# A change to a kernel

A Trainium2 kernel in raw Bass. Each change is traced through the code before it is run; then its result is given, and at the end why.

## The inputs

From the reference program:

~~~python
kernel_name = 'mk_hybrid_d1_jaxref_r8_7b8462'
~~~

The reference program's inputs, by name, type and shape:

~~~text
L0_attn_a_x: float32 [2, 1024, 128]
L0_attn_a_Wq: float32 [128, 1024]
L0_attn_a_Wkv: float32 [128, 128]
L0_attn_a_Wout: float32 [1024, 128]
L0_attn_a_bout: float32 [128]
L0_attn_a_rel_emb: float32 [32, 16]
L0_attn_b_qkv_w: float32 [128, 384]
L0_attn_b_qkv_b: float32 [384]
L0_attn_b_w1_write: float32 [128, 64]
L0_attn_b_w2_write: float32 [128, 64]
L0_attn_b_w1_read: float32 [128, 64]
L0_attn_b_w2_read: float32 [128, 64]
L0_attn_b_kv_geo_w: float32 [128, 256]
L0_attn_b_out_w: float32 [128, 128]
L0_attn_b_out_b: float32 [128]
L0_attn_b_kv_gate: float32 []
L0_attn_b_mem_scale: float32 [16]
L0_attn_b_decay_logits: float32 [16]
L0_ffn_router_w: float32 [128, 8]
L0_ffn_w1: float32 [8, 128, 512]
L0_ffn_b1: float32 [8, 512]
L0_ffn_w2: float32 [8, 512, 128]
L0_ffn_b2: float32 [8, 128]
~~~

## The kernel

This version passes the check below. Parts that the changes do not touch are left out, as marked.

~~~python
import numpy as np
import concourse.bass as bass
from concourse import mybir
from contextlib import ExitStack
F32 = mybir.dt.float32
F32R = mybir.dt.float32r
BF16 = mybir.dt.bfloat16
I32 = mybir.dt.int32
ALU = mybir.AluOpType
ACT = mybir.ActivationFunctionType
AX = mybir.AxisListType
P = 128
BATCH, SEQ, D = 2, 1024, 128
TOK = BATCH * SEQ
TILES = TOK // P
# ... lines 16 to 22 stand in the diff
BUCKETS, MAX_DIST = 32, 128
BIAS_W = 2 * P
BIAS_M = P + BIAS_W - 1
B_HEADS, B_DH = 16, 8
GRP = 4
REP = P // (GRP * B_DH)
PAIRS = 21
ROWS = 7 * B_HEADS
E, F, CAP = 8, 512, TOK // 8
FB = F // P
SLOTS = E * CAP
DW = D + 4
class Chain:
    def __init__(self, eng, sem):
        self.eng, self.sem, self.n = eng, sem, 0
# ... lines 38 to 41 left out
class Phase:
    def __init__(self, nc, name):
        self.nc, self.name = nc, name
    def __enter__(self):
        self.ctx, self.used = ExitStack(), []
        return self
    def sem(self, name):
        sem = self.ctx.enter_context(self.nc.semaphore(f"{self.name}_{name}"))
        self.used.append(sem)
        return sem
    def psum(self, name, shape):
        return self.ctx.enter_context(self.nc.psum_tensor(f"{self.name}_{name}", shape, F32))
    def sb(self, name, shape, dt=F32):
        return self.ctx.enter_context(self.nc.sbuf_tensor(f"{self.name}_{name}", shape, dt))
    def block(self):
        return self.ctx.enter_context(self.nc.Block())
    def __exit__(self, *a):
        out = self.ctx.__exit__(*a)
        runs = []
        for n in sorted(sem.num for sem in self.used):
            if runs and runs[-1].stop == n:
                runs[-1] = range(runs[-1].start, n + 1)
            else:
                runs.append(range(n, n + 1))
        for run in runs:
            self.nc.sync.sem_clear(run)
        return out
# ... lines 69 to 83 left out
def wide(x):
    return x.unsqueeze(2).to_broadcast([P, BLK, E])
def count_places(nc, route, c, out):
    nc.tensor.matmul(out, route.upper[:, :], chunk(route.mask_bf, c), start=True, stop=False)
    for i in range(c * BLK):
        nc.tensor.matmul(out, route.ones_bf[:, :], route.mask_bf[:, i:i + 1, :].to_broadcast([P, BLK, E]), start=False, stop=False)
# ... lines 90 to 96 stand in the diff
        var, rank, best, mask, mask_bf, ex = route.var, route.rank, route.best, route.mask, route.mask_bf, route.ex
        kept, row, m1, m2, m3, m4, found, slot = route.kept, route.row, route.m1, route.m2, route.m3, route.m4, route.found, route.slot
        dev = ph.sb("dev", [P, TILES])
        bank = [ph.psum(f"bank{i}", [P, BANK]) for i in range(NC)]
        logit = [ph.psum(f"logit{i}", [P, BANK // E, E]) for i in range(2)]
        count = [ph.psum(f"count{i}", [P, BANK // E, E]) for i in range(2)]
# ... lines 103 to 108 stand in the diff
        def nth(c):
            return c - first + 1
        @block.tensor
        def _(pe):
            def turn(c):
                for j in range(BLK):
                    i = c * BLK + j
                    pe.wait_ge(xn_ready, i - first * BLK + 1)
                    ins = nc.tensor.transpose(bank[c][:, j * P:(j + 1) * P], xn[:, i, 0:D], ident[:, :])
                ins.then_inc(turned, 1)
# ... lines 119 to 129 left out
            if first == 0:
                turn(0)
                logits(0)
                counts(0)
                turn(1)
                for c in range(1, NC):
                    logits(c)
                    if c + 1 < NC:
# ... lines 138 to 146 stand in the diff
        def _(act):
            def deviation(k):
                act.wait_ge(var_ready, k + 1)
                rows = slice(parts[k].start, parts[k].stop)
                nc.scalar.activation(dev[:, rows], var[:, rows], ACT.Sqrt).then_inc(dev_ready, 1)
            def copy(c):
                act.wait_ge(turned, nth(c))
                b, at = c // (QT // BLK), 1 + (c % (QT // BLK)) * BANK
                nc.scalar.activation(xnT[:, b, at:at + BANK], bank[c][:, :], ACT.Copy).then_inc(copied, 1)
# ... lines 156 to 161 stand in the diff
            copy(first)
            if not first:
                deviation(1)
            for c in CHUNKS:
                if c > first:
# ... lines 167 to 169 left out
        def _(dve):
            link = Chain(dve, chain)
            def variance(k):
                for i in parts[k]:
                    ins = nc.vector.bn_aggr(route.moments[:, i, :], stats[:, i, :])
                link(ins)
                rows = slice(parts[k].start, parts[k].stop)
                nc.vector.tensor_scalar(var[:, rows], route.rstd[:, rows], EPS, None, ALU.add).then_inc(var_ready, 1)
# ... lines 178 to 200 left out
            def place(c):
                here = count[c % 2][:, 0:BLK, :]
                dve.wait_ge(counted, nth(c))
                nc.vector.scalar_tensor_tensor(chunk(kept, c), here, float(CAP), chunk(mask, c), ALU.is_le, ALU.mult)
                link(nc.vector.tensor_tensor(chunk(row, c), here, chunk(route.spare_e, c), ALU.subtract))
# ... lines 206 to 211 stand in the diff
                normal(0)
                variance(1)
# ... lines 214 to 220 left out
                for c in range(1, NC):
                    choose(c)
# ... lines 223 to 231 stand in the diff
                    choose(c)
                    weigh(c)
                    place(c)
# ... lines 235 to 241 stand in the diff
def send_tiles(nc, tiles, route, xe_dram, sent):
    for i in tiles:
        nc.gpsimd.indirect_dma_start(out=xe_dram[:, :], out_offset=bass.IndirectOffsetOnAxis(ap=route.slot[:, i:i + 1], axis=0),
                                     in_=route.rows[:, i, :], in_offset=None).then_inc(sent, 16)
def attention_a(nc, name, xnT, wq, KH, KL, Vd, bias_near, woa, X, stats, ident, raw_0, QS_0, bias_loaded, biased, copies, beside):
    HS = 8
    SETS = BATCH * A_HEADS // HS
    GROUPS = SETS * QT
    UNITS = GROUPS * HS
    RING, SLOTS_S, RUN = 4, 3, 3
# ... lines 252 to 295 left out
    with Phase(nc, name) as ph:
        score = [ph.psum(f"score{i}", [P, 2 * BANK]) for i in range(2)]
        bank = [ph.psum(f"slot{i}", [P, BANK]) for i in range(SLOTS_S)]
# ... lines 299 to 312 left out
        summed, scaled, added = (ph.sem(n) for n in ("summed", "scaled", "added"))
        block = ph.block()
# ... lines 315 to 328 left out
        def _(pe):
# ... lines 330 to 359 left out
            def turn(g, i, half):
                dst = open_slot(slot["ab"[half], (g, i)])
                if i == 0:
                    pe.wait_ge(exp_done, (g + 1) * HS)
                for jj in range(BLK):
                    ins = nc.tensor.transpose(dst[:, jj * P:(jj + 1) * P], probs(g)[:, 2 * jj + half, i * P:(i + 1) * P], ident[:, :])
                ins.then_inc(slot_filled, 1)
# ... lines 367 to 384 left out
            def project(g):
                b, s = place(g)
                dst = open_slot(slot["y", g])
                pe.wait_ge(scaled, g + 1)
                if g == 0:
                    pe.wait_ge(biased, 1)
                for jj in range(BLK):
                    ins = nc.tensor.matmul(dst[:, 0:P], OT[g % 2][:, jj * P:(jj + 1) * P], woa[:, s * BLK + jj, :],
                                           start=jj == 0, stop=jj == BLK - 1)
                ins.then_inc(slot_filled, 1)
# ... lines 395 to 414 left out
        def _(dve):
# ... lines 416 to 447 left out
            def scale_sums(g):
                dve.wait_ge(summed, steps_before[g + 1])
# ... lines 450 to 453 left out
            def add(g):
# ... lines 455 to 459 left out
                if s:
                    dve.wait_ge(added, g // QT * QT - QT + tile(g) + 1)
                x = X[:, b * QT + tile(g), :]
                nc.vector.tensor_tensor(x, x, bank[u % SLOTS_S][:, 0:P], ALU.add).then_inc(added, 1)
                if s:
                    dve.wait_ge(added, g + 1)
# ... lines 466 to 479 left out
        def _(act):
            def copy_queries(g):
# ... lines 482 to 485 left out
                nc.scalar.activation(raw[g % 2][:, :], bank[u % SLOTS_S][:, :], ACT.Copy, scale=scale).then_inc(copied, 1)
            def high_queries(g, half):
# ... lines 488 to 491 left out
                nc.scalar.activation(QS[g % 2][half].rearrange("p j q -> p (j q)")[own, :], raw[g % 2][own, :], ACT.Copy).then_inc(high_done, 1)
# ... lines 493 to 501 left out
            def move(g, i):
                k, u = step_no[g, i], slot["a", (g, i)]
                act.wait_ge(slot_filled, u + 1)
                if k >= RING:
                    act.wait_ge(summed, k - RING + 1)
                nc.scalar.activation(pts[0][k % RING][:, :], bank[u % SLOTS_S][:, :], ACT.Copy).then_inc(moved_a, 1)
            def spread_rows(g):
# ... lines 509 to 512 left out
                nc.scalar.activation(R[g % 2][:, :], bank[u % SLOTS_S][:, :], ACT.Copy).then_inc(spread, 1)
            for g, j in TICKS:
# ... lines 515 to 517 left out
                if 0 < g <= GROUPS:
# ... lines 519 to 522 left out
                if g + 1 < GROUPS and j == QAT:
                    copy_queries(g + 1)
# ... lines 525 to 531 stand in the diff
                for half in range(2):
                    pool.wait_ge(high_done, 2 * (g - 1) + half + 1)
# ... lines 534 to 547 left out
            for g in range(GROUPS):
                widen(g)
                if g + 2 < GROUPS:
                    pool.wait_ge(widened, g + 1)
                    split_queries(g + 2)
                if g == 0:
                    copies(pool, "weights")
                if g == 2:
# ... lines 556 to 562 stand in the diff
    T_STEPS = tuple((c, kt) for c in range(SEQ // BANK) for kt in range((c + 1) * HALF))
    PER = len(S_STEPS)
    GROUPS = BATCH * NG
    STEPS = GROUPS * PER
    LAG = 10
    VW = V9.shape[-1]
    RING, SLOTS_S = 4, 3
# ... lines 570 to 612 left out
    with Phase(nc, name) as ph:
        st = ph.psum("st", [P, GRP, BANK])
        bank = [ph.psum(f"slot{i}", [P, BANK]) for i in range(SLOTS_S)]
# ... lines 616 to 629 left out
        oT = [xnT[:, 1, 1 + i * BANK:1 + (i + 1) * BANK] for i in range(2)]
        half, slope = ph.sb("half", [P, QT]), ph.sb("slope", [P, QT])
        x_biased, oT_ready, summed, var_ready, guessed = (ph.sem(n) for n in ("x_biased", "oT_ready", "summed", "var_ready", "guessed"))
        xn_ready, xnT_ready, ranked, exped, marked, placed, chain = (ph.sem(n) for n in ("xn_ready", "xnT_ready", "ranked", "exped", "marked", "placed", "chain"))
        freed_by = {"ot": oT_ready, "y": summed, "xt": xnT_ready, "logit": ranked, "count": placed}
        block = ph.block()
# ... lines 636 to 651 left out
        def _(pe):
# ... lines 653 to 660 left out
            def project(c):
                dst = open_slot(slot["y", c])
                pe.wait_ge(oT_ready, c + 1)
                for j in range(BLK):
                    ins = nc.tensor.matmul(dst[:, j * P:(j + 1) * P], oT[c][:, j * P:(j + 1) * P], w_out[:, :], start=True, stop=True)
                ins.then_inc(slot_filled, 1)
# ... lines 667 to 680 left out
            beside = {"ot": turn_out, "y": project, "xt": turn_normal, "logit": logits, "count": counts}
# ... lines 682 to 728 left out
            def turn(u, blocks):
                dst = open_slot(u)
                for j in range(HALF):
                    ins = nc.tensor.transpose(dst[:, j * P:(j + 1) * P], blocks[:, j, :], ident[:, :])
                ins.then_inc(slot_filled, 1)
# ... lines 734 to 761 left out
        def _(dve):
# ... lines 763 to 814 left out
            def add_out(c):
                u = slot["y", c]
                dve.wait_ge(slot_filled, u + 1)
                dve.wait_ge(x_biased, 1)
                x = X[:, c * BLK:(c + 1) * BLK, :]
                nc.vector.tensor_tensor(x, x, bank[u % SLOTS_S][:, :].rearrange("p (j d) -> p j d", j=BLK), ALU.add).then_inc(summed, 1)
                dve.wait_ge(summed, c + 1)
                for i in range(c * BLK, (c + 1) * BLK):
                    ins = nc.vector.bn_stats(stats[:, i, :], X[:, i, :])
                link(ins)
            def variance():
                for i in range(QT):
                    ins = nc.vector.bn_aggr(route.moments[:, i, :], stats[:, i, :])
                link(ins)
                nc.vector.memset(half[:, :], -0.5)
                nc.vector.tensor_scalar(route.token[:, :], route.spare[:, :], -(SLOTS + 1.0), None, ALU.add)
                nc.vector.tensor_scalar(route.var[:, 0:QT], route.rstd[:, 0:QT], EPS, None, ALU.add).then_inc(var_ready, 1)
# ... lines 832 to 894 left out
        def _(act):
# ... lines 896 to 902 left out
            for n in range(0, STEPS + 1):
# ... lines 904 to 906 left out
                if n >= 1 and ends_chunk(n - 1):
# ... lines 908 to 911 left out
                    nc.scalar.activation(OT[i % 2][:, :], pv[:, :], ACT.Copy).then_inc(out_ready, 1)
                for kind, c in BESIDE.get(n, ()):
                    if kind in ("ot", "xt"):
                        u = slot[kind, c]
                        act.wait_ge(slot_filled, u + 1)
                        dst = oT[c][:, :] if kind == "ot" else xnT[:, 0, 1 + c * BANK:1 + (c + 1) * BANK]
                        nc.scalar.activation(dst, bank[u % SLOTS_S][:, :], ACT.Copy).then_inc(freed_by[kind], 1)
# ... lines 919 to 924 stand in the diff
                b, g = j // QT // NG, j // QT % NG
# ... lines 926 to 929 left out
                nc.gpsimd.tensor_tensor(alone[j % RING][:, :, :], QS4[:, g, at:at + P].bitcast(F32).unsqueeze(1).to_broadcast([P, GRP, P]),
                                        hmask.unsqueeze(2).to_broadcast([P, GRP, P]), ALU.mult).then_inc(q_alone, 1)
            made = 0
            for n in range(-LAG, STEPS):
# ... lines 934 to 937 left out
                if n in (0, PER):
                    bias_out(n // PER).then_inc(x_biased, 1)
# ... lines 940 to 942 left out
                if n >= 0 and on_diagonal(n):
                    c, kt, lo = t_part(n)
                    for pair in range(2):
                        pool.wait_ge(exp_done, 2 * n + pair + 1)
# ... lines 947 to 993 stand in the diff
    ident = col["ident"]
    lo, hi = COLS["bucket"]
    with Phase(nc, "open") as ph:
        stats, mv = ph.sb("stats", [P, TILES, 6]), ph.sb("mv", [P, TILES, 2])
        var, dev, rstd = ph.sb("var", [P, TILES]), ph.sb("dev", [P, TILES]), ph.sb("rstd", [P, TILES])
        g_ps = ph.psum("g", [P, BANK])
        bank = [ph.psum(f"bank{i}", [P, BANK]) for i in range(2)]
# ... lines 1001 to 1004 left out
        x_loaded = [ph.sem(f"x_loaded{b}") for b in range(BATCH)]
        zeroed, g_done, g_ready, g_stored = (ph.sem(n) for n in ("zeroed", "g_done", "g_ready", "g_stored"))
        chain, var_ready, dev_ready = ph.sem("chain"), ph.sem("var_ready"), ph.sem("dev_ready")
        xn_ready, turned, copied = ph.sem("xn_ready"), ph.sem("turned"), ph.sem("copied")
# ... lines 1009 to 1011 left out
        block = ph.block()
        def tiles(b):
            return slice(b * QT, (b + 1) * QT)
        @block.sync
        def _(sp):
            sp.dma_start(tab[0:BUCKETS + 1, lo:hi], t["table"][0:BUCKETS + 1, lo:hi]).then_inc(buckets_loaded, 16)
            sp.dma_start(rel[0:BUCKETS, :], t["rel_emb"]).then_inc(buckets_loaded, 16)
            sp.dma_start(X[:, tiles(0), :], t["x"].rearrange("b (t p) d -> p (b t) d", p=P)[:, tiles(0), :]).then_inc(x_loaded[0], 16)
            sp.dma_start(ident, t["table"][:, 0:P]).then_inc(ident_loaded, 16)
            for i in range(2):
                sp.dma_start(wkv[:, i, :, :], bass.AP(tensor=t["Wkv"].tensor, offset=i * A_DH, ap=[[2 * A_DH, P], [0, 2], [1, A_DH]])
                             ).then_inc(wkv_loaded, 16)
            sp.dma_start(X[:, tiles(1), :], t["x"].rearrange("b (t p) d -> p (b t) d", p=P)[:, tiles(1), :]).then_inc(x_loaded[1], 16)
            sp.wait_ge(g_ready, 1)
            sp.dma_start(by_dist_dram[:, :], g_sb[:, :]).then_inc(g_stored, 16)
            sp.dma_start(wqa[:, :], t["Wq"]).then_inc(wq_loaded, 16)
            sp.wait_ge(g_stored, 16)
            expand(sp, 0)
            sp.dma_start(tab[:, P:lo], t["table"][:, P:lo]).then_inc(rest_loaded, 16)
            sp.wait_ge(expanded[0], 16)
            load_bias(sp, 0)
            expand(sp, 1)
        @block.gpsimd
        def _(pool):
            nc.gpsimd.memset(bias_near[:, :, 0:BANK - BIAS_W], 0.0).then_inc(q_low, 1)
            for half in range(2):
                pool.wait_ge(q_low, half + 1)
                pool.wait_ge(q_high, half + 1)
                q, own, other = QS[half].rearrange("p j q -> p (j q)"), OWN[half], OWN[1 - half]
                nc.gpsimd.tensor_tensor(q[other, :], raw[own, :], q[own, :].bitcast(F32), ALU.subtract).then_inc(q_low, 1)
            pool.wait_ge(q_low, 3)
        @block.tensor
        def _(pe):
            def turn(c):
                if c >= 2:
                    pe.wait_ge(copied, c - 1)
                for j in range(BLK):
                    i = c * BLK + j
                    pe.wait_ge(xn_ready, i + 1)
                    ins = nc.tensor.transpose(bank[c % 2][:, j * P:(j + 1) * P], xn[:, i, 0:D], ident[:, :])
                ins.then_inc(turned, 1)
# ... lines 1053 to 1089 left out
        def _(act):
            def deviation(b):
                act.wait_ge(var_ready, b + 1)
                nc.scalar.activation(dev[:, tiles(b)], var[:, tiles(b)], ACT.Sqrt).then_inc(dev_ready, 1)
            def copy(c):
                act.wait_ge(turned, c + 1)
                b, at = c // 2, 1 + (c % 2) * BANK
                nc.scalar.activation(xnT[:, b, at:at + BANK], bank[c % 2][:, :], ACT.Copy).then_inc(copied, 1)
            def move_keys(c):
                act.wait_ge(k_done, c + 1)
                nc.scalar.activation(KH[:, c * BANK:(c + 1) * BANK], kp[c % 2][:, :], ACT.Copy).then_inc(high, 1)
            def copy_queries():
                act.wait_ge(q_done, 1)
                nc.scalar.activation(raw[:, :], q_ps[:, :], ACT.Copy, scale=-(A_DH ** -0.5)).then_inc(q_copied, 1)
            def high_queries(half):
                own = OWN[half]
                act.wait_ge(q_copied, 1)
                nc.scalar.activation(QS[half].rearrange("p j q -> p (j q)")[own, :], raw[own, :], ACT.Copy).then_inc(q_high, 1)
# ... lines 1108 to 1121 left out
        def _(dve):
            link = Chain(dve, chain)
            def statistics(b):
# ... lines 1125 to 1131 left out
                nc.vector.tensor_scalar(var[:, tiles(b)], mv[:, tiles(b), 1], EPS, None, ALU.add).then_inc(var_ready, 1)
# ... lines 1133 to 1161 left out
            for c in range(1, NC):
                low_keys(c)
                move_values(c)
            dve.wait_ge(rest_loaded, 16)
            nc.vector.tensor_copy(upper_bf[:, :], col["upper"])
# ... lines 1167 to 1173 stand in the diff
        xen = [ph.sb(f"xen{i}", [P, 2, D]) for i in range(RING)]
        xeT = [ph.sb(f"xeT{i}", [P, CAP]) for i in range(RING)]
        hT = [ph.sb(f"hT{i}", [P, FB, CAP]) for i in range(RING)]
        ye = [ph.sb(f"ye{i}", [P, 2, D]) for i in range(RING)]
        t_ps = [ph.psum(f"t{i}", [P, BANK])[:, 0:CAP] for i in range(RING)]
        h_ps = [ph.psum(f"h{i}", [P, 2, CAP]) for i in range(2 * RING)]
        y_ps = [ph.psum(f"y{c}", [P, BANK])[:, 0:D] for c in range(2)]
        normed, turned, xeT_ready, h_done = ph.sem("normed"), ph.sem("turned"), ph.sem("xeT_ready"), ph.sem("h_done")
        relu_act, relu_dve, y_done, biased, ye_ready = (ph.sem(n) for n in ("relu_act", "relu_dve", "y_done", "biased", "ye_ready"))
        xe_ready = [ph.sem(f"xe_ready{e}") for e in range(E)]
        returned = [ph.sem(f"returned{i}") for i in range(RING)]
# ... lines 1185 to 1204 stand in the diff
                fetch(sp)
        @block.tensor
        def _(pe):
            def turn(e):
                if e >= RING:
                    pe.wait_ge(xeT_ready, e - RING + 1)
                for c in range(2):
                    pe.wait_ge(normed, 2 * e + c + 1)
                    ins = nc.tensor.transpose(t_ps[e % RING][:, c * P:(c + 1) * P], xen[e % RING][:, c, :], ident[:, :])
                ins.then_inc(turned, 1)
            def first(e):
                pe.wait_ge(xeT_ready, e + 1)
                pe.wait_ge(weights[e], 48)
# ... lines 1218 to 1225 left out
            def second(e):
                pe.wait_ge(relu_act, e + 1)
                pe.wait_ge(relu_dve, e + 1)
                for c in range(2):
# ... lines 1230 to 1234 left out
                    ins.then_inc(y_done, 1)
# ... lines 1236 to 1245 left out
        def _(act):
            def copy(e):
                act.wait_ge(turned, e + 1)
                if e >= RING:
                    act.wait_ge(h_done, 2 * (e - RING) + 2)
                nc.scalar.activation(xeT[e % RING][:, :], t_ps[e % RING][:, :], ACT.Copy).then_inc(xeT_ready, 1)
            def relu(e):
                act.wait_ge(h_done, 2 * e + 1)
                if e >= RING:
                    act.wait_ge(y_done, 2 * (e - RING + 1))
# ... lines 1256 to 1267 left out
        def _(dve):
            def normal(e):
                dve.wait_ge(xe_ready[e], 16)
                if e >= RING:
                    dve.wait_ge(turned, e - RING + 1)
# ... lines 1273 to 1302 left out
def value_blocks(room):
    return room[:, 0:TILES * B_HEADS * 32].rearrange("p (t h d) -> p t h d", t=TILES, h=B_HEADS)
def geometry(nc, X, fetched, stats, xn, xnT, w_geo, sel, decay_logits, scale_row, kv_gate, gate, ident, constants, w_q, q_bias, q_scale, QS4,
# ... lines 1306 to 1308 left out
    NB = 6
    with Phase(nc, "geo") as ph:
# ... lines 1311 to 1322 left out
        V9 = value_blocks(room)
# ... lines 1324 to 1326 left out
        bank = [ph.psum(f"bank{i}", [P, BANK]) for i in range(NB)]
# ... lines 1328 to 1331 left out
        turned, used = ph.sem("turned"), ph.sem("used")
        summed, inverted, scaled_read = ph.sem("summed"), ph.sem("inverted"), ph.sem("scaled_read")
# ... lines 1334 to 1340 left out
        NC = TILES // BLK
        zeroed, shifted, q_done, q_ready = ph.sem("zeroed"), ph.sem("shifted"), ph.sem("q_done"), ph.sem("q_ready")
        NG, NK = H // GRP, 3
# ... lines 1344 to 1358 left out
        block = ph.block()
# ... lines 1360 to 1363 left out
        def _(pool):
# ... lines 1365 to 1396 left out
        def _(pe):
            def turn(c):
                if c >= 2:
                    pe.wait_ge(copied, c - 1)
                for j in range(BLK):
                    i = c * BLK + j
                    pe.wait_ge(xn_ready, i + 1)
                    ins = nc.tensor.transpose(turns[c % 2][:, j * P:(j + 1) * P], xn[:, i, 0:D], ident[:, :])
                ins.then_inc(x_turned, 1)
            def project(u):
                if u % 2 == 0:
                    pe.wait_ge(copied, u // 2 + 1)
                if u >= NB:
                    pe.wait_ge(g_moved, u - NB + 1)
                out = bank[u % NB]
                for j in range(2):
                    i, o = 2 * u + j, j * 16 * H
                    b, at = i // QT, (i % QT) * P
                    nc.tensor.matmul(out[:, o:o + 64], xnT[:, b, at:at + P], w_geo[:, 0:64], start=True, stop=True)
                    ins = nc.tensor.matmul(out[:, o + 64:o + 256], xnT[:, b, 1 + at:1 + at + P], w_geo[:, 64:256], start=True, stop=True)
                ins.then_inc(g_done, 1)
# ... lines 1418 to 1580 left out
        def _(dve):
# ... lines 1582 to 1586 left out
            def variance(b):
                for i in range(b * QT, (b + 1) * QT):
                    ins = nc.vector.bn_aggr(mv[:, i, :], stats[:, i, :])
                link(ins)
                tiles = slice(b * QT, (b + 1) * QT)
                nc.vector.tensor_scalar(var[:, tiles], mv[:, tiles, 1], EPS, None, ALU.add).then_inc(var_ready, 1)
            def inverse(b):
                tiles = slice(b * QT, (b + 1) * QT)
# ... lines 1595 to 1600 left out
            def cross(b, halves):
# ... lines 1602 to 1611 left out
                first, second = (x[:, n, :, :].rearrange("p (f w t) c h -> p f w (t c h)", w=2, t=QT // 2) for x in (T1, T2))
# ... lines 1613 to 1799 left out
def build(nc, t, out):
    ctx = ExitStack()
    with ctx:
        def sb(name, shape, dt=F32):
            return ctx.enter_context(nc.sbuf_tensor(name, shape, dt))
        def dram(name, shape):
            return nc.dram_tensor(name, shape, F32, kind="Internal")
        rows, xn, xnT = sb("rows", [P, TILES, DW]), sb("xn", [P, TILES, DW]), sb("xnT", [P, BATCH, SEQ + 1])
        X = rows[:, :, 0:D]
        tab = sb("tab", [P, TABLE_W])
        col = {k: tab[:, lo:hi] for k, (lo, hi) in COLS.items()}
        ident = col["ident"]
# ... lines 1812 to 1814 left out
        router, b1T = sb("router", [P, E]), sb("b1T", [P, FB, E])
# ... lines 1816 to 1818 left out
        wob, boutb = sb("wob", [P, 1, D]), sb("boutb", [P, D])
        kv_gate, scale_row, decay = sb("kv_gate", [P, 1]), sb("scale_row", [P, B_HEADS]), sb("decay", [P, 1])
        slot = sb("slot", [P, TILES], I32)
# ... lines 1822 to 1828 stand in the diff
        KH, KL = (attn.enter_context(nc.sbuf_tensor(n, [P, TOK], F32R)) for n in ("KH", "KL"))
        Vd = attn.enter_context(nc.sbuf_tensor("Vd", [P, TILES, P], F32))
        wqa = attn.enter_context(nc.sbuf_tensor("wqa", [P, A_HEADS * A_DH], F32))
        bias_near = attn.enter_context(nc.sbuf_tensor("bias_near", [P, A_HEADS, BANK], F32))
        ph = attn.enter_context(Phase(nc, "setup"))
# ... lines 1834 to 1836 left out
        wq_loaded, bias_loaded = ph.sem("wq_loaded"), [ph.sem(f"bias_loaded{i}") for i in range(2)]
# ... lines 1838 to 1843 stand in the diff
            sp.dma_start(bias_dram[:, :].rearrange("(h p) w -> h p w", p=P)[heads_of(i)],
                         bass.AP(tensor=by_dist_dram, offset=heads_of(i).start * BIAS_M + P - 1,
                                 ap=[[BIAS_M, A_HEADS // 2], [-1, P], [1, BIAS_W]])).then_inc(expanded[i], 16)
# ... lines 1847 to 1853 stand in the diff
                sp.dma_start(bouta[:, :], row(t["bout"], D)).then_inc(out_loaded, 16)
                for dst, src in (
                    [(router[:, :], t["router_w"]), (qkvw[:, :], t["qkv_w"]), (geow[:, :], t["kv_geo_w"]),
                     (k_bias[:, :], row(t["qkv_b"], D, D)), (wob[:, 0, :], t["out_w"]), (boutb[:, :], row(t["out_b"], D)),
                     (kv_gate[:, :], bass.AP(tensor=t["kv_gate"].tensor, offset=0, ap=[[0, P], [1, 1]])),
                     (scale_row[:, :], row(t["mem_scale"], B_HEADS))]
                    + [(w_geo[:, i, :], t[k]) for i, k in enumerate(("w1_write", "w1_read", "w2_write", "w2_read"))]
# ... lines 1861 to 1870 left out
                for f in range(FB):
                    sp.dma_start(b1T[:, f, :], t["b1"][:, f * P:(f + 1) * P].rearrange("e p -> p e"), allow_slow_non_contiguous=True).then_inc(small, 16)
                sp.wait_ge(expanded[1], 16)
                load_bias(sp, 1)
# ... lines 1875 to 1880 stand in the diff
        def copies(pool, what, b=None):
            if what == "clear":
                nc.gpsimd.memset(xn[:, :, 0:D], 0.0).then_inc(cleared, 1)
                pool.wait_ge(cleared, 1)
            elif what == "bias":
                pool.wait_ge(out_loaded, 32)
                mine = X[:, b * QT:(b + 1) * QT, :]
                nc.gpsimd.tensor_tensor(mine, mine, bouta[:, :].unsqueeze(1).to_broadcast([P, QT, D]), ALU.add).then_inc(biased, 1)
# ... lines 1889 to 1903 left out
        raw_0 = attn.enter_context(nc.sbuf_tensor("raw_0", [P, BANK], F32))
        QS_0 = [attn.enter_context(nc.sbuf_tensor(f"QS_0{c}", [P, BLK, P], F32R)) for c in "ab"]
        opening(nc, t, X, rows[:, :, D].bitcast(I32), xn, xnT, tab, col, wkv, rel, g_sb, by_dist_dram, bias_near, upper_bf, ones_bf, KH, KL, Vd, wqa, raw_0, QS_0,
# ... lines 1907 to 1916 stand in the diff
                        for e in range(E):
# ... lines 1918 to 1937 stand in the diff
            later = a.enter_context(nc.sbuf_tensor("later", [P, BANK], F32))
            cols = [a.enter_context(nc.sbuf_tensor(f"cols{i}", [P, QT, P], F32)) for i in range(2)]
            QS4 = a.enter_context(nc.sbuf_tensor("QS4", [P, B_HEADS // GRP, TOK], F32R))
            with nc.sbuf_tensor("q_rest", [P, B_HEADS // GRP, TOK], F32) as q_rest:
                pass
            KS4 = a.enter_context(nc.sbuf_tensor("KS4", [P, B_HEADS // GRP, TOK], F32R))
            room = a.enter_context(nc.sbuf_tensor("room", [P, 2 * TILES * PAIRS * B_HEADS], F32))
            def constants():
                nc.gpsimd.tensor_copy(ones_r[:, :], col["ones"])
                nc.gpsimd.memset(later[:, 0:BANK - P], 0.0)
                nc.gpsimd.tensor_copy(later[:, BANK - P:], col["window"])
                for c in cols:
                    nc.gpsimd.memset(c[:, :, :], 0.0)
            geometry(nc, X, fetched, stats, xn, xnT, geow[:, :], col["sel"].rearrange("p (g h) -> p g h", g=3), decay, scale_row, kv_gate, gate_b, ident,
                     constants, w_q, q_bias, col["qscale"], QS4, w_kv, k_bias, v_bias, wob[:, 0, :], boutb[:, :], q_rest, KS4, room)
# ... lines 1953 to 1963 stand in the diff
    nc = bacc.Bacc("TRN2", target_bir_lowering=False, num_devices=1)
# ... lines 1965 to 1977 left out
~~~

## The check

Each version is built for the chip and then run in the instruction-level simulator with its race detector on. The run must end, and the outputs must be finite and agree with the reference within bounds. A version can fail by a data race, a semaphore race, a deadlock, NaN or inf, wrong values, a read of memory that it has not written, or a refusal by the build. The simulator fills memory that was never written with NaN and refuses most reads of bytes that still belong to an earlier tile.

## Change 1, to the kernel above

~~~diff
--- before.py
+++ after.py
@@ -16,7 +16,6 @@
 QT = SEQ // P
 BANK = 512
 BLK = BANK // P
-AHEAD = 2
 EPS = 1e-5
 MASKED = 1e30
 A_HEADS, A_DH = 16, 64
@@ -90,7 +89,7 @@
     for s in range(1, BLK):
         ins = nc.tensor.matmul(out[:, s:BLK, :], route.ones_bf[:, :], route.mask_bf[:, c * BLK:(c + 1) * BLK - s, :], start=False, stop=s == BLK - 1)
     return ins
-def dispatch(nc, name, X, stats, xn, xnT, ident, router, route, first, xe_dram, sent, loads):
+def dispatch(nc, name, X, stats, xn, xnT, ident, router, route, first, xe_dram, sent, loads, out_b=None):
     NC = TILES // BLK
     CHUNKS = range(first, NC)
     with Phase(nc, name) as ph:
@@ -103,6 +102,10 @@
         chain, var_ready, dev_ready = ph.sem("chain"), ph.sem("var_ready"), ph.sem("dev_ready")
         xn_ready, turned, copied, routed = ph.sem("xn_ready"), ph.sem("turned"), ph.sem("copied"), ph.sem("routed")
         masked, counted, placed, ranked, exped = (ph.sem(n) for n in ("masked", "counted", "placed", "ranked", "exped"))
+        if first:
+            oT = [xnT[:, 0, 1 + i * BANK:1 + (i + 1) * BANK] for i in range(NC - first)]
+            y_turned, y_moved, y_done, summed, warm = (ph.sem(n) for n in ("y_turned", "y_moved", "y_done", "summed", "warm"))
+            warmth = ph.sb("warmth", [P, 1])
         block = ph.block()
         loads(block)
         parts = (range(0, 2 * BLK), range(2 * BLK, TILES)) if first == 0 else tuple(range(c * BLK, (c + 1) * BLK) for c in CHUNKS)
@@ -138,9 +141,18 @@
                         turn(c + 1)
                     counts(c)
             else:
+                w_out, O_all = out_b, xn[:, :, 0:D]
+                for k, c in enumerate(CHUNKS):
+                    for j in range(BLK):
+                        ins = nc.tensor.transpose(bank[k][:, j * P:(j + 1) * P], O_all[:, c * BLK + j, :], ident[:, :])
+                    ins.then_inc(y_turned, 1)
+                for k, c in enumerate(CHUNKS):
+                    pe.wait_ge(y_moved, k + 1)
+                    for j in range(BLK):
+                        ins = nc.tensor.matmul(bank[k][:, j * P:(j + 1) * P], oT[k][:, j * P:(j + 1) * P], w_out[:, :], start=True, stop=True)
+                    ins.then_inc(y_done, 1)
                 for c in CHUNKS:
                     turn(c)
-                for c in CHUNKS:
                     logits(c)
                     counts(c)
         @block.scalar
@@ -156,6 +168,12 @@
             def exponential(c):
                 act.wait_ge(ranked, nth(c))
                 nc.scalar.activation(chunk(ex, c), chunk(rank, c), ACT.Exp).then_inc(exped, 1)
+            if first:
+                act.wait_ge(warm, 1)
+                nc.scalar.activation(warmth[:, :], warmth[:, :], ACT.Sqrt)
+                for k in range(NC - first):
+                    act.wait_ge(y_turned, k + 1)
+                    nc.scalar.activation(oT[k][:, :], bank[k][:, :], ACT.Copy).then_inc(y_moved, 1)
             deviation(0)
             if first:
                 deviation(1)
@@ -206,6 +224,17 @@
                 link(nc.vector.tensor_tensor(chunk(row, c), chunk(row, c), chunk(kept, c), ALU.mult))
                 link(nc.vector.tensor_reduce(chunk(found, c), chunk(row, c), AX.X, ALU.add))
                 nc.vector.scalar_tensor_tensor(chunk(slot, c), chunk(found, c), -1.0, chunk(route.spare, c), ALU.add, ALU.add).then_inc(placed, 1)
+            def add_out(k):
+                tiles = slice((first + k) * BLK, (first + k + 1) * BLK)
+                dve.wait_ge(y_done, k + 1)
+                nc.vector.tensor_tensor(X[:, tiles, :], X[:, tiles, :], bank[k][:, :].rearrange("p (j d) -> p j d", j=BLK), ALU.add).then_inc(summed, 1)
+                dve.wait_ge(summed, k + 1)
+                for i in range(tiles.start, tiles.stop):
+                    ins = nc.vector.bn_stats(stats[:, i, :], X[:, i, :])
+                link(ins)
+            if first:
+                nc.vector.memset(warmth[:, :], 1.0).then_inc(warm, 1)
+                add_out(0)
             variance(0)
             if first == 0:
                 inverse(0)
@@ -223,9 +252,10 @@
                     weigh(c)
                     place(c)
             else:
-                variance(1)
                 inverse(0)
                 normal(first)
+                add_out(1)
+                variance(1)
                 inverse(1)
                 normal(first + 1)
                 for c in CHUNKS:
@@ -235,7 +265,7 @@
         @block.gpsimd
         def _(pool):
             if first:
-                send_tiles(nc, range(AHEAD, first * BLK), route, xe_dram, sent)
+                send_tiles(nc, range(0, first * BLK), route, xe_dram, sent)
             for c in CHUNKS:
                 pool.wait_ge(placed, nth(c))
                 send_tiles(nc, range(c * BLK, (c + 1) * BLK), route, xe_dram, sent)
@@ -525,7 +555,9 @@
                 for half in range(2):
                     if g + 1 < GROUPS and j == QAT + 1 + half:
                         high_queries(g + 1, half)
-        beside(block)
+        def first_batch_done(sp):
+            sp.wait_ge(added, GROUPS // 2)
+        beside(block, first_batch_done)
         @block.gpsimd
         def _(pool):
             def split_queries(g):
@@ -556,7 +588,7 @@
                     copies(pool, "bias", 1)
                 if g == 3:
                     copies(pool, "lines")
-def attention_b(nc, name, QS4, KS4, V9, O_all, ident, hmask, ones_r, later, cols, bias_out, X, stats, w_out, xn, xnT, router, route):
+def attention_b(nc, name, QS4, KS4, V9, O_all, ident, hmask, ones_r, later, cols, bias_out, X, stats, w_out, xn, xnT, router, route, keep):
     NG = B_HEADS // GRP
     HALF = BANK // P
     S_STEPS = tuple((qt, c) for qt in range(QT) for c in range(1 + qt // HALF))
@@ -919,6 +951,10 @@
                     if kind == "count":
                         act.wait_ge(ranked, c + 1)
                         nc.scalar.activation(chunk(route.ex, c), chunk(route.rank, c), ACT.Exp).then_inc(exped, 1)
+        @block.sync
+        def _(sp):
+            sp.wait_ge(summed, QT // BLK)
+            keep(sp)
         @block.gpsimd
         def _(pool):
             def query_alone(j):
@@ -947,47 +983,6 @@
                         part = probT[n % 2][:, 2 * pair:2 * pair + 2, lo:lo + P]
                         nc.gpsimd.affine_select(part, part, [[0, 2], [1, P]], ALU.is_ge, 0.0, base=0,
                                                 channel_multiplier=-1).then_inc(masked, 1)
-def project_out(nc, name, O_all, w_out, X, stats, ident, first, route, xe_dram, sent):
-    with Phase(nc, name) as ph:
-        NC = TILES // BLK
-        CHUNKS = range(first, NC)
-        pt = [ph.psum(f"pt{i}", [P, BANK]) for i in range(NC)]
-        y_ps = [ph.psum(f"y{i}", [P, BLK, P]) for i in range(NC)]
-        oT = [ph.sb(f"oT{i}", [P, BANK]) for i in range(NC)]
-        turned, moved, y_done, summed = ph.sem("turned"), ph.sem("moved"), ph.sem("y_done"), ph.sem("summed")
-        block = ph.block()
-        @block.tensor
-        def _(pe):
-            def turn(c):
-                for j in range(BLK):
-                    ins = nc.tensor.transpose(pt[c][:, j * P:(j + 1) * P], O_all[:, c * BLK + j, :], ident[:, :])
-                ins.then_inc(turned, 1)
-            def project(c):
-                pe.wait_ge(moved, c - first + 1)
-                for j in range(BLK):
-                    ins = nc.tensor.matmul(y_ps[c][:, j, :], oT[c][:, j * P:(j + 1) * P], w_out[:, :], start=True, stop=True)
-                ins.then_inc(y_done, 1)
-            for c in CHUNKS:
-                turn(c)
-            for c in CHUNKS:
-                project(c)
-        @block.scalar
-        def _(act):
-            for c in CHUNKS:
-                act.wait_ge(turned, c - first + 1)
-                nc.scalar.activation(oT[c][:, :], pt[c][:, :], ACT.Copy).then_inc(moved, 1)
-        @block.vector
-        def _(dve):
-            for c in CHUNKS:
-                tiles = slice(c * BLK, (c + 1) * BLK)
-                dve.wait_ge(y_done, c - first + 1)
-                nc.vector.tensor_tensor(X[:, tiles, :], X[:, tiles, :], y_ps[c][:, :, :], ALU.add).then_inc(summed, 1)
-                dve.wait_ge(summed, c - first + 1)
-                for i in range(c * BLK, (c + 1) * BLK):
-                    nc.vector.bn_stats(stats[:, i, :], X[:, i, :])
-        @block.gpsimd
-        def _(pool):
-            send_tiles(nc, range(0, AHEAD), route, xe_dram, sent)
 def opening(nc, t, X, token, xn, xnT, tab, col, wkv, rel, g_sb, by_dist_dram, bias_near, upper_bf, ones_bf, KH, KL, Vd, wqa, raw, QS,
             wq_loaded, expand, expanded, load_bias):
     NC = TILES // BLK
@@ -1167,7 +1162,7 @@
             nc.vector.tensor_scalar(xn[:, :, D].bitcast(I32), col["spare"], -1.0, None, ALU.add)
             nc.vector.tensor_copy(token, col["token"])
             nc.vector.tensor_copy(ones_bf[:, :], col["ones"])
-def experts(nc, name, route, b1T, w1, w2, b2, weights, sent, xe_dram, ident, stored, rows_out, last_row, fetch):
+def experts(nc, name, route, b1T, w1, w2, b2, weights, sent, xe_dram, ident, stored, keep, rows_out, last_row, fetch):
     with Phase(nc, name) as ph:
         RING = 2
         xe = ph.sb("xe", [P, SLOTS // P, DW])
@@ -1185,20 +1180,21 @@
         block = ph.block()
         @block.gpsimd
         def _(pool):
+            bound = {} if last_row is None else dict(bounds_check=nc.gpsimd.to_reg(last_row), oob_is_err=False)
             pool.wait_ge(stored, 16 * BATCH)
             for e in range(E):
                 for c in range(2):
                     pool.wait_ge(ye_ready, 2 * e + c + 1)
                     token = xe[:, 2 * e + c, D:D + 1].bitcast(I32)
                     pool.indirect_dma_start(out=rows_out, out_offset=bass.IndirectOffsetOnAxis(ap=token, axis=0),
-                                            in_=ye[e % RING][:, c, :], in_offset=None, bounds_check=last_row, oob_is_err=False
-                                            ).then_inc(returned[e % RING], 16)
+                                            in_=ye[e % RING][:, c, :], in_offset=None, **bound).then_inc(returned[e % RING], 16)
         @block.sync
         def _(sp):
             sp.wait_ge(sent, 16 * TILES)
             for e in range(E):
                 sp.dma_start(xe[:, 2 * e:2 * e + 2, :], bass.AP(tensor=xe_dram, offset=e * (CAP * DW), ap=[[2 * DW, P], [DW, 2], [1, DW]])
                              ).then_inc(xe_ready[e], 16)
+            keep(sp)
             for i in range(RING):
                 sp.wait_ge(returned[i], 32 * (E // RING))
             if fetch is not None:
@@ -1822,7 +1818,7 @@
         stats = sb("stats", [P, TILES, 6])
         bias_dram = dram("bias_by_query_and_key", [A_HEADS * P, BIAS_W])
         by_dist_dram = dram("bias_by_distance", [B_HEADS, BIAS_M])
-        xe_dram, moved = [dram(f"to_experts{k}", [SLOTS + TOK, DW]) for k in range(2)], dram("moved", [TOK, D])
+        xe_dram, moved = [dram(f"to_experts{k}", [SLOTS + TOK, DW]) for k in range(2)], dram("moved", [SLOTS + TOK, D])
         def row(a, n, offset=0):
             return bass.AP(tensor=a.tensor, offset=offset, ap=[[0, P], [1, n]])
         attn = ExitStack()
@@ -1838,6 +1834,14 @@
         expanded = [ph.sem(f"expanded{i}") for i in range(2)]
         biased, cleared = ph.sem("biased"), ph.sem("cleared")
         LATE = 8 + 4
+        routing = ctx.enter_context(Phase(nc, "routing"))
+        sent, stored = ([routing.sem(f"{n}{k}") for k in range(2)] for n in ("sent", "stored"))
+        fetched = [routing.sem(f"fetched{c}") for c in range(TILES // BLK)]
+        by_row = moved[0:TOK, :].rearrange("(p t) d -> p t d", t=TILES)
+        all_rows = by_row, out.rearrange("b (t p) d -> p (b t) d", p=P)
+        def keep_rows(sp, k, b):
+            tiles = slice(b * QT, (b + 1) * QT)
+            sp.dma_start(all_rows[k][:, tiles, :], X[:, tiles, :]).then_inc(stored[k], 16)
         def heads_of(i):
             return slice(i * A_HEADS // 2, (i + 1) * A_HEADS // 2)
         def expand(sp, i):
@@ -1847,7 +1851,7 @@
         def load_bias(sp, i):
             sp.dma_start(bias_near[:, heads_of(i), BANK - BIAS_W:],
                          bias_dram[:, :].rearrange("(h p) w -> p h w", p=P)[:, heads_of(i), :]).then_inc(bias_loaded[i], 16)
-        def last_loads(block):
+        def last_loads(block, first_batch_done):
             @block.sync
             def _(sp):
                 sp.dma_start(woa[:, :, :], t["Wout"].rearrange("(j p) d -> p j d", p=P)).then_inc(out_loaded, 16)
@@ -1875,6 +1879,8 @@
                 sp.wait_ge(cleared, 1)
                 for k in range(2):
                     sp.dma_start(bass.AP(tensor=xe_dram[k], offset=0, ap=[[DW, P], [P * DW, TILES], [1, DW]]), xn[:, :, :]).then_inc(zfill, 16)
+                first_batch_done(sp)
+                keep_rows(sp, 0, 0)
                 sp.wait_ge(zfill, 32)
                 sp.wait_ge(late, 16 * LATE)
                 sp.wait_ge(small, 16 * (1 + ROWS // B_HEADS + GRP * REP + FB))
@@ -1907,10 +1913,10 @@
                 wq_loaded, expand, expanded, load_bias)
         consts = (upper_bf, ones_bf) + tuple(col[k].rearrange("p (t e) -> p t e", t=TILES) for k in ("prio", "spare_e")) + (col["spare"],)
         route = Routing(woa[:, :, :].rearrange("p j d -> p (j d)"), consts, slot, rows)
-        def moe(name, k, sent, first, rows_out, all_rows, fetch=None):
+        def moe(name, k, first, rows_out, last_row=None, fetch=None, out_b=None):
             with Phase(nc, name + "_weights") as w:
                 w1, w2, b2 = w.sb("w1", [P, E, F]), w.sb("w2", [P, E, FB, D]), w.sb("b2", [P, E, D])
-                weights, stored = [w.sem(f"expert{e}") for e in range(E)], w.sem("stored")
+                weights = [w.sem(f"expert{e}") for e in range(E)]
                 def loads(block):
                     @block.sync
                     def _(sp):
@@ -1918,20 +1924,15 @@
                             sp.dma_start(w1[:, e, :], t["w1"][e]).then_inc(weights[e], 16)
                             sp.dma_start(w2[:, e, :, :], t["w2"][e].rearrange("(f p) d -> p f d", p=P)).then_inc(weights[e], 16)
                             sp.dma_start(b2[:, e, :], row(t["b2"], D, e * D)).then_inc(weights[e], 16)
-                        for b in range(BATCH):
-                            tiles = slice(b * QT, (b + 1) * QT)
-                            sp.dma_start(all_rows[:, tiles, :], X[:, tiles, :]).then_inc(stored, 16)
-                dispatch(nc, name + "_ln", X, stats, xn, xnT, ident, router, route, first, xe_dram[k], sent, loads)
-                experts(nc, name + "_experts", route, b1T, w1, w2, b2, weights, sent, xe_dram[k], ident, stored, rows_out, TOK - 1, fetch)
+                dispatch(nc, name + "_ln", X, stats, xn, xnT, ident, router, route, first, xe_dram[k], sent[k], loads, out_b)
+                experts(nc, name + "_experts", route, b1T, w1, w2, b2, weights, sent[k], xe_dram[k], ident, stored[k],
+                        lambda sp: keep_rows(sp, k, 1), rows_out, last_row, fetch)
         with attn:
             attention_a(nc, "attn_a", xnT, wqa, KH, KL, Vd, bias_near, woa, X, stats, ident, raw_0, QS_0, bias_loaded, biased, copies, last_loads)
-        routing = ctx.enter_context(Phase(nc, "routing"))
-        sent, fetched = [routing.sem(f"sent{k}") for k in range(2)], [routing.sem(f"fetched{c}") for c in range(TILES // BLK)]
-        by_row = moved[:, :].rearrange("(p t) d -> p t d", t=TILES)
         def fetch(sp):
             for c in range(TILES // BLK):
                 sp.dma_start(X[:, c * BLK:(c + 1) * BLK, :], by_row[:, c * BLK:(c + 1) * BLK, :]).then_inc(fetched[c], 16)
-        moe("moe1", 0, sent[0], 0, moved[:, :], by_row, fetch)
+        moe("moe1", 0, 0, moved[:, :], fetch=fetch)
         with ExitStack() as a:
             gate_b = a.enter_context(nc.sbuf_tensor("gate_b", [P, TILES, B_HEADS], F32))
             ones_r = a.enter_context(nc.sbuf_tensor("ones_r", [P, P], F32R))
@@ -1953,11 +1954,9 @@
             def bias_out(b):
                 mine = X[:, b * QT:(b + 1) * QT, :]
                 return nc.gpsimd.tensor_tensor(mine, mine, boutb[:, :].unsqueeze(1).to_broadcast([P, QT, D]), ALU.add)
-            O = a.enter_context(nc.sbuf_tensor("Ob", [P, TILES, D], F32))
-            attention_b(nc, "attn_b", QS4, KS4, value_blocks(room), O, ident, col["hmask"], ones_r, later, cols, bias_out,
-                        X, stats, wob[:, 0, :], xn, xnT, router, route)
-            project_out(nc, "out_b", O, wob[:, 0, :], X, stats, ident, QT // BLK, route, xe_dram[1], sent[1])
-        moe("moe2", 1, sent[1], QT // BLK, out.rearrange("b s d -> (b s) d"), out.rearrange("b (t p) d -> p (b t) d", p=P))
+            attention_b(nc, "attn_b", QS4, KS4, value_blocks(room), xn[:, :, 0:D], ident, col["hmask"], ones_r, later, cols, bias_out,
+                        X, stats, wob[:, 0, :], xn, xnT, router, route, lambda sp: keep_rows(sp, 1, 0))
+        moe("moe2", 1, QT // BLK, out.rearrange("b s d -> (b s) d"), TOK - 1, out_b=wob[:, 0, :])
 def kernel(**inputs):
     import concourse.bacc as bacc
     from concourse.bass_utils import run_bass_kernel_spmd
~~~

### Trace

1. Hunks in order.
   - `AHEAD` goes. `dispatch` gains `out_b`.
   - For `first` it gains `oT` in `xnT[:, 0]`, five semaphores and `warmth`.
   - PE gets eight transposes and eight matmuls through `bank[0]` and `bank[1]`, and the turn/logits/counts loops merge.
   - ACT gets a warm-up Sqrt and two copies. DVE gets `add_out`, with the `variance(1)` order changed.
   - Pool sends tiles 0..7 in one place.
   - `attention_a` passes `first_batch_done`. `attention_b` gets a sync block with `keep`. `project_out` is removed.
   - `experts` gets `keep` and optional bounds through `to_reg`.
   - `moved` grows to 4096 rows. The `routing` phase opens earlier. `stored` becomes two routing semaphores.
   - `O_all` becomes `xn[:, :, 0:D]`.

2. PSUM in `dispatch`. The allocation is four `bank`, two `logit` and two `count`, which is eight banks. With first=2, PE transposes O tiles 8..11 into `bank[0]` and 12..15 into `bank[1]`. ACT reads `bank[k]` after `y_turned` k+1. PE rewrites it after `pe.wait_ge(y_moved, k + 1)`. DVE reads it after `y_done` k+1. `turn(2)` and `turn(3)` use `bank[2]` and `bank[3]`, so nothing overwrites a bank still being added. Each 128-column matmul has `start=True`. Clearing bits leaves the data of its neighbours, and no partial sum is open, as the Trainium skill's PSUM page describes `first_mm`.

3. Can `normal(first)` overwrite `xn` tiles while PE still transposes O from them? DVE reaches it only after `add_out(0)` waits `y_done` 1. That increment sits on the matmul of k=0, after both transpose groups in PE order. The skill's TensorE page states that MATMULs start and complete in program order, and transposes are MATMULs. So tiles 8..15 have all been read by then. `normal(3)` comes still later.

4. Does `oT` collide with the normalized data in `xnT`? `oT[0]`, `oT[1]` cover `xnT[:, 0, 1:513]` and `[513:1025]`, and the row has 1025 columns. `copy(c)` for c=2,3 has b = c//2 = 1. The batch-0 data left by `attention_b` had its logits taken in that phase. No printed reader in this dispatch needs it, since CHUNKS is 2,3.

5. Progress of the four queues.
   - DVE: memset raises `warm`, then `add_out(0)`, `variance(0)` (`var_ready` 1), `inverse(0)`, `normal(2)`, `add_out(1)`, `variance(1)`, `inverse(1)`, `normal(3)`, then choose/weigh/place per chunk.
   - ACT: Sqrt, copies k=0,1, `deviation(0)`, `deviation(1)`, `copy(2)`. `deviation(1)` waits `var_ready` 2, which needs `dev_ready` 1 (already given) and `y_done` 2, which needs only the earlier ACT copies.
   - PE: `turn(2)`, `logits(2)`, `counts(2)`, `turn(3)`. `counts(2)` needs the mask from `choose(2)`, after `normal(3)`, and nothing printed there needs `turn(3)`.
   - ACT `copy(3)` needs `turned` 2. The exponential's exact place is left out, but if `exponential(2)` precedes it, `ranked` 1 does not need chunk 3. If it follows, it waits for `turn(3)`, which needs `counts(2)`, and `masked` comes from choose before weigh. No cycle appears in the printed lines.

6. DVE dependencies: `add_out` waits its own `summed` before bn_stats reads X, and the last bn_stats goes through `link` before `variance`. `parts` are 8..11 and 12..15, matching the tiles of k=0 and k=1. `y_ps` was [P,4,128], and the rearranged bank has the same shape. `warmth` is written before `warm` and touched once by ACT afterwards.

7. `O_all` inside `attention_b` shares `xn` with the batch-0 normals. Can a normal of tile 0..7 destroy O first? Normals follow `variance`, which needs stats of all eight tiles. Those follow `summed`, `project`, `oT_ready`, `slot_filled` of the transposes that read O. The "ot" chunks for c=0 and 1 both lie upstream. Batch 1 O uses tiles 8..15, which the normals do not touch. The lines that write O are left out. Columns 0:D exclude the index column D, and `xn` lives in `ctx`, so batch 1 survives until the next dispatch.

8. First early store: 16*2/8 = 4 sets of 8 tiles, `GROUPS` = 32. `added` 16 covers g=0..15. The set-1 wait `g // QT * QT - QT + tile(g) + 1` pairs sets 0 and 1, so batch 0 ends at 16. Group 0 waited `biased` 1. The store is queued after both zero fills and every printed late load, so its wait starves no load. It reads tiles 0..7 while DVE writes 8..15.

9. Second early store: `summed` in `attention_b` reaches 2 after chunks 0 and 1, each after `x_biased` 1. `bias_out(1)` touches only tiles 8..15. DVE writes to other `rows` columns miss 0:D.

10. `stored[k]` takes 16 early and 16 in `experts`. Pool waits 32, the full total, so an intermediate mix cannot satisfy it. The `experts` store is issued after the `xe` loads, with no wait on Pool between, so no cycle forms. X tiles 8..15 are final in both cases. Scatters over the stored rows follow the 32, and `fetch` follows both `returned` waits of 128 (8 scatters each), so reading `moved` and overwriting X is ordered too.

11. Does removing bounds on `moved` send an index outside? Empty slots hold `col["spare"] - 1.0`. `route.token = spare - (SLOTS + 1)` gives spare = 2049 + token, so the index is 2048 + token, 2048..4095. The new height is 2048 + 2048 = 4096 rows. `by_row` reads only 0..2047, so the padding rows are never fetched. The indices differ per zero-filled row, so two scatters do not name one row. The second layer keeps bound 2047 against `out`.

12. Pool sends: removed 0..1 plus 2..7 equals the new 0..7, and then 8 more, so `sent[1]` reaches 256 = 16*16. Slots and rows for 0..7 come from `attention_b`, whose block has ended. `routing` semaphores outlive the setup phase opened before them. `Phase.__exit__` clears only its own numbers in runs, so `sent` and `stored` keep their counts. Whether the builder minds the non-nested release is not printed.

13. Forecast: no ordering hole found. The riskiest new access is the overlay of O on `xn`. It closes through `dve.wait_ge(y_done, k + 1)` behind in-order transposes, and through the `summed` chain in `attention_b`. Residual doubt lies in left-out uses of `xn` and in builder details such as `to_reg`. A pass is expected.

Verdict before the run: it passes the check (chance of passing: 82 in 100).

### Result

The version passed the check. It also gave the right result on a Trainium2 chip.

## Why change 1 passed

A near version was refused by the build:

~~~text
AssertionError: ran out of SBUF while allocating tensor moe2_ln_oT0 (dt.float32[128, 512]); need 2048B, have 960B (base=228384, top=229344)
  line 1948, in build: moe("moe2", 1, sent[1], QT // BLK, out.rearrange("b s d -> (b s) d"), out.rearrange("b (t p) d -> p (b t) d", p=P),
  line 1913, in moe: dispatch(nc, name + "_ln", X, stats, xn, xnT, ident, router, route, first, xe_dram[k], sent, loads, out_b)
  line 106, in dispatch: oT = [ph.sb(f"oT{i}", [P, BANK]) for i in range(NC - first)]
  line 54, in sb: return self.ctx.enter_context(self.nc.sbuf_tensor(f"{self.name}_{name}", shape, dt))
~~~

From that version to this one (the hunks that bear on the fault; 13 others are left out):

~~~diff
--- before.py
+++ after.py
@@ -104,5 +104,5 @@
         masked, counted, placed, ranked, exped = (ph.sem(n) for n in ("masked", "counted", "placed", "ranked", "exped"))
         if first:
-            oT = [ph.sb(f"oT{i}", [P, BANK]) for i in range(NC - first)]
+            oT = [xnT[:, 0, 1 + i * BANK:1 + (i + 1) * BANK] for i in range(NC - first)]
             y_turned, y_moved, y_done, summed, warm = (ph.sem(n) for n in ("y_turned", "y_moved", "y_done", "summed", "warm"))
             warmth = ph.sb("warmth", [P, 1])
@@ -142,5 +142,5 @@
                     counts(c)
             else:
-                O_all, w_out = out_b
+                w_out, O_all = out_b, xn[:, :, 0:D]
                 for k, c in enumerate(CHUNKS):
                     for j in range(BLK):
@@ -1943,9 +1955,7 @@
                 mine = X[:, b * QT:(b + 1) * QT, :]
                 return nc.gpsimd.tensor_tensor(mine, mine, boutb[:, :].unsqueeze(1).to_broadcast([P, QT, D]), ALU.add)
-            O = a.enter_context(nc.sbuf_tensor("Ob", [P, TILES, D], F32))
-            attention_b(nc, "attn_b", QS4, KS4, value_blocks(room), O, ident, col["hmask"], ones_r, later, cols, bias_out,
-                        X, stats, wob[:, 0, :], xn, xnT, router, route)
-            moe("moe2", 1, sent[1], QT // BLK, out.rearrange("b s d -> (b s) d"), out.rearrange("b (t p) d -> p (b t) d", p=P),
-                out_b=(O, wob[:, 0, :]))
+            attention_b(nc, "attn_b", QS4, KS4, value_blocks(room), xn[:, :, 0:D], ident, col["hmask"], ones_r, later, cols, bias_out,
+                        X, stats, wob[:, 0, :], xn, xnT, router, route, lambda sp: keep_rows(sp, 1, 0))
+        moe("moe2", 1, QT // BLK, out.rearrange("b s d -> (b s) d"), TOK - 1, out_b=wob[:, 0, :])
 def kernel(**inputs):
     import concourse.bacc as bacc
~~~

The place most easily broken is the storage of the projection merged into `dispatch`. The near version declared `oT = [ph.sb(f"oT{i}", [P, BANK]) ...]`, 2048 B per partition each. It also called `moe("moe2", ...)` inside `with ExitStack() as a`, where `QS4`, `KS4`, `room`, `cols` and `Ob` are still allocated. Those five alone are 32768 + 32768 + 43008 + 8192 + 8192 = 124928 B. The expert weights add 36864 B. The message names `moe2_ln_oT0`: it needs 2048 B and finds 960.

This version allocates neither buffer. `oT` is `xnT[:, 0, 1 + i * BANK:1 + (i + 1) * BANK]`, O is `xn[:, :, 0:D]`, and the `moe2` call stands outside `a`, so everything in `a` is released first. The rule, that live SBUF tensors must fit together, comes from the message.

The reuse needs order. `normal(first)` overwrites O tiles 8..11 only after `add_out(0)` has passed `dve.wait_ge(y_done, k + 1)`. That increment follows both transpose groups on PE, and the TensorE page says MATMULs complete in program order. `oT` ends at column 1024 of batch 0, while `copy(2)` and `copy(3)` write batch 1. Inside `attention_b`, batch 0 normals follow the statistics, which follow `summed` and hence the transposes of O.

The trace in hindsight. The forecast was right. Steps 3, 4 and 7 decided it: they order the reuse of `xn` and separate the halves of `xnT`. The gap is space: no step observes that the `moe2` call stands outside `a` or that `oT` and O now cost no new SBUF, which is what the near run failed on. Steps 5 and 7 rested partly on left-out lines (the place of the exponential on ACT, the writers of O). Step 12 left open the non-nested release of `routing` and step 13 left open `to_reg`; the result settles that the builder accepts both.

To carry over. When a separate phase is merged into a later one, add up which scopes are still open at the new call. If its buffers are laid over existing ones, find the wait that puts the last read of the old data before the first overwrite.
